# Hybrid recurrence/attention/MoE kernel: early issue of the recurrence's output matmuls over all eight PSUM banks, and part of the MoE normalisation and count-spreading DMAs moved to the GpSimd queue

A Trainium2 kernel in raw Bass, reviewed for correctness before it was run.

## The reference

~~~python
import numpy as np
import jax
import jax.numpy as jnp
def _softmax(x, axis=-1):
    return jax.nn.softmax(x, axis=axis)
def _gelu(x):
    return jax.nn.gelu(x, approximate=True)
def _silu(x):
    return jax.nn.silu(x)
def _sigmoid(x):
    return jax.nn.sigmoid(x)
def _layernorm(x, axis=-1, eps=1e-05):
    m = jnp.mean(x, axis=axis, keepdims=True)
    v = jnp.var(x, axis=axis, keepdims=True)
    return (x - m) / jnp.sqrt(v + eps)
def _scatter_add(tgt, idx, src, axis=0):
    return tgt.at[idx].add(src)
def _segment_sum(src, seg, n):
    return jax.ops.segment_sum(src, seg, n)
kernel_name = 'mk_hybrid_d1_jaxref_r8_0af0e0'
def setup_inputs(seed: int=0):
    np.random.seed(seed)
    _w = jnp.asarray
    def _L0_attn_a_setup():
        import jax, jax.numpy as jnp
        import numpy as np
        key = jax.random.key(seed)
        ks = jax.random.split(key, 8)
        B, L, DIM, INNER = (4, 512, 128, 64)
        return {'x': jax.random.normal(ks[0], (B, L, DIM), dtype=jnp.float32), 'w_a': jax.random.normal(ks[1], (2 * INNER, DIM), dtype=jnp.float32) * DIM ** (-0.5), 'w_x': jax.random.normal(ks[2], (2 * INNER, DIM), dtype=jnp.float32) * DIM ** (-0.5), 'w_out': jax.random.normal(ks[3], (DIM, INNER), dtype=jnp.float32) * INNER ** (-0.5), 'mat_v_real': jax.random.normal(ks[4], (INNER, INNER), dtype=jnp.float32), 'mat_v_imag': jax.random.normal(ks[5], (INNER, INNER), dtype=jnp.float32), 'last_hidden_real': jax.random.normal(ks[6], (INNER,), dtype=jnp.float32), 'last_hidden_imag': jax.random.normal(ks[7], (INNER,), dtype=jnp.float32)}
    _L0_attn_a_in = _L0_attn_a_setup()
    def _L0_attn_b_setup():
        import jax, jax.numpy as jnp
        import numpy as np
        B, L, E, H = (2, 512, 128, 16)
        D = E // H
        CHUNK = 32
        def _linear_attention(x, W_qkv, W_out):
            Bz, Lz, Ez = x.shape
            scale = D ** (-0.5)
            qkv = x @ W_qkv.T
            qkv = qkv.reshape(Bz, Lz, 3, H, D).transpose(2, 0, 3, 1, 4)
            q, k, v = (qkv[0], qkv[1], qkv[2])
            q = (jax.nn.elu(q) + 1.0) * scale
            k = jax.nn.elu(k) + 1.0
            nc = Lz // CHUNK
            def to_chunks(t):
                return t.reshape(Bz, H, nc, CHUNK, D).transpose(2, 0, 1, 3, 4)
            qc, kc, vc = (to_chunks(q), to_chunks(k), to_chunks(v))
            causal = jnp.tril(jnp.ones((CHUNK, CHUNK), dtype=x.dtype))
            def step(carry, inp):
                S, Z = carry
                qi, ki, vi = inp
                attn = jnp.einsum('bhld,bhmd->bhlm', qi, ki) * causal
                num = jnp.einsum('bhlm,bhme->bhle', attn, vi) + jnp.einsum('bhld,bhde->bhle', qi, S)
                den = attn.sum(-1) + jnp.einsum('bhld,bhd->bhl', qi, Z)
                S = S + jnp.einsum('bhmd,bhme->bhde', ki, vi)
                Z = Z + ki.sum(axis=2)
                return ((S, Z), (num, den))
            S0 = jnp.zeros((Bz, H, D, D), dtype=x.dtype)
            Z0 = jnp.zeros((Bz, H, D), dtype=x.dtype)
            _, (num, den) = jax.lax.scan(step, (S0, Z0), (qc, kc, vc))
            num = num.transpose(1, 2, 0, 3, 4).reshape(Bz, H, Lz, D)
            den = den.transpose(1, 2, 0, 3).reshape(Bz, H, Lz)
            den = jnp.maximum(den, 1e-06)
            out = num / den[..., None]
            out = out.transpose(0, 2, 1, 3).reshape(Bz, Lz, Ez)
            return out @ W_out.T
        key = jax.random.key(seed)
        k1, k2, k3 = jax.random.split(key, 3)
        x = jax.random.normal(k1, (B, L, E), dtype=jnp.float32)
        W_qkv = jax.random.normal(k2, (3 * E, E), dtype=jnp.float32) * 0.02
        W_out = jax.random.normal(k3, (E, E), dtype=jnp.float32) * 0.02
        return {'x': x, 'W_qkv': W_qkv, 'W_out': W_out}
    _L0_attn_b_in = _L0_attn_b_setup()
    def _L0_ffn_setup():
        import jax, jax.numpy as jnp
        import numpy as np
        import math
        B, L, D = (4, 512, 128)
        F = 512
        E = 16
        CAP_FACTOR = 1.0
        EPS = 1e-05
        key = jax.random.key(seed)
        ks = jax.random.split(key, 8)
        std = 0.02
        return {'x': jax.random.normal(ks[0], (B, L, D), dtype=jnp.float32), 'norm_weight': jnp.ones((D,), dtype=jnp.float32), 'router_weight': jax.random.normal(ks[1], (E, D), dtype=jnp.float32) * std, 'router_bias': jnp.zeros((E,), dtype=jnp.float32), 'fc1_weight': jax.random.normal(ks[2], (E, F, D), dtype=jnp.float32) * std, 'fc1_bias': jnp.zeros((E, F), dtype=jnp.float32), 'fc2_weight': jax.random.normal(ks[3], (E, D, F), dtype=jnp.float32) * std, 'fc2_bias': jnp.zeros((E, D), dtype=jnp.float32)}
    _L0_ffn_in = _L0_ffn_setup()
    _d = {'L0_attn_a_x': _L0_attn_a_in['x'], 'L0_attn_a_w_a': _L0_attn_a_in['w_a'], 'L0_attn_a_w_x': _L0_attn_a_in['w_x'], 'L0_attn_a_w_out': _L0_attn_a_in['w_out'], 'L0_attn_a_mat_v_real': _L0_attn_a_in['mat_v_real'], 'L0_attn_a_mat_v_imag': _L0_attn_a_in['mat_v_imag'], 'L0_attn_a_last_hidden_real': _L0_attn_a_in['last_hidden_real'], 'L0_attn_a_last_hidden_imag': _L0_attn_a_in['last_hidden_imag'], 'L0_attn_b_W_qkv': _L0_attn_b_in['W_qkv'], 'L0_attn_b_W_out': _L0_attn_b_in['W_out'], 'L0_ffn_norm_weight': _L0_ffn_in['norm_weight'], 'L0_ffn_router_weight': _L0_ffn_in['router_weight'], 'L0_ffn_router_bias': _L0_ffn_in['router_bias'], 'L0_ffn_fc1_weight': _L0_ffn_in['fc1_weight'], 'L0_ffn_fc1_bias': _L0_ffn_in['fc1_bias'], 'L0_ffn_fc2_weight': _L0_ffn_in['fc2_weight'], 'L0_ffn_fc2_bias': _L0_ffn_in['fc2_bias']}
    _x0 = _d['L0_attn_a_x']
    _d['L0_attn_a_x'] = jax.random.normal(jax.random.fold_in(jax.random.key(seed), 1), (2, 2048, 128), dtype=_x0.dtype)
    del _x0
    return _d
def reference(L0_attn_a_x, L0_attn_a_w_a, L0_attn_a_w_x, L0_attn_a_w_out, L0_attn_a_mat_v_real, L0_attn_a_mat_v_imag, L0_attn_a_last_hidden_real, L0_attn_a_last_hidden_imag, L0_attn_b_W_qkv, L0_attn_b_W_out, L0_ffn_norm_weight, L0_ffn_router_weight, L0_ffn_router_bias, L0_ffn_fc1_weight, L0_ffn_fc1_bias, L0_ffn_fc2_weight, L0_ffn_fc2_bias):
    def _L0_attn_a_ref(x, w_a, w_x, w_out, mat_v_real, mat_v_imag, last_hidden_real, last_hidden_imag):
        import jax, jax.numpy as jnp
        import numpy as np
        b, l, dim = x.shape
        inner = mat_v_real.shape[0]
        V = jax.lax.complex(mat_v_real, mat_v_imag)
        Vinv = jnp.linalg.inv(V)
        h0 = jax.lax.complex(last_hidden_real, last_hidden_imag)
        xf = x.astype(jnp.float32)
        a2 = (xf @ w_a.T).reshape(b, l, inner, 2)
        a_mag2 = a2[..., 0] ** 2 + a2[..., 1] ** 2
        a = jax.lax.complex(a2[..., 0], a2[..., 1]) * (jax.lax.rsqrt(a_mag2) * jax.nn.sigmoid(jnp.log(a_mag2)))
        x2 = (xf @ w_x.T).reshape(b, l, inner, 2)
        x_mag2 = x2[..., 0] ** 2 + x2[..., 1] ** 2
        xc = jax.lax.complex(x2[..., 0], x2[..., 1]) * (jax.lax.rsqrt(x_mag2) * x_mag2)
        x_roll = jnp.concatenate([jnp.broadcast_to(h0, (b, 1, inner)), xc[:, :-1]], axis=1)
        u = jnp.einsum('mn,bln->blm', Vinv, x_roll)
        def combine(c1, c2):
            a1, b1 = c1
            a2_, b2 = c2
            return (a2_ * a1, a2_ * b1 + b2)
        _, s = jax.lax.associative_scan(combine, (a, a * u), axis=1)
        h = jnp.einsum('mn,bln->blm', V, s) + xc
        return (h.real @ w_out.T).astype(x.dtype)
    def _L0_attn_b_ref(x, W_qkv, W_out):
        import jax, jax.numpy as jnp
        import numpy as np
        B, L, E, H = (2, 512, 128, 16)
        D = E // H
        CHUNK = 32
        def _linear_attention(x, W_qkv, W_out):
            Bz, Lz, Ez = x.shape
            scale = D ** (-0.5)
            qkv = x @ W_qkv.T
            qkv = qkv.reshape(Bz, Lz, 3, H, D).transpose(2, 0, 3, 1, 4)
            q, k, v = (qkv[0], qkv[1], qkv[2])
            q = (jax.nn.elu(q) + 1.0) * scale
            k = jax.nn.elu(k) + 1.0
            nc = Lz // CHUNK
            def to_chunks(t):
                return t.reshape(Bz, H, nc, CHUNK, D).transpose(2, 0, 1, 3, 4)
            qc, kc, vc = (to_chunks(q), to_chunks(k), to_chunks(v))
            causal = jnp.tril(jnp.ones((CHUNK, CHUNK), dtype=x.dtype))
            def step(carry, inp):
                S, Z = carry
                qi, ki, vi = inp
                attn = jnp.einsum('bhld,bhmd->bhlm', qi, ki) * causal
                num = jnp.einsum('bhlm,bhme->bhle', attn, vi) + jnp.einsum('bhld,bhde->bhle', qi, S)
                den = attn.sum(-1) + jnp.einsum('bhld,bhd->bhl', qi, Z)
                S = S + jnp.einsum('bhmd,bhme->bhde', ki, vi)
                Z = Z + ki.sum(axis=2)
                return ((S, Z), (num, den))
            S0 = jnp.zeros((Bz, H, D, D), dtype=x.dtype)
            Z0 = jnp.zeros((Bz, H, D), dtype=x.dtype)
            _, (num, den) = jax.lax.scan(step, (S0, Z0), (qc, kc, vc))
            num = num.transpose(1, 2, 0, 3, 4).reshape(Bz, H, Lz, D)
            den = den.transpose(1, 2, 0, 3).reshape(Bz, H, Lz)
            den = jnp.maximum(den, 1e-06)
            out = num / den[..., None]
            out = out.transpose(0, 2, 1, 3).reshape(Bz, Lz, Ez)
            return out @ W_out.T
        return _linear_attention(x, W_qkv, W_out)
    def _L0_ffn_ref(x, norm_weight, router_weight, router_bias, fc1_weight, fc1_bias, fc2_weight, fc2_bias):
        import jax, jax.numpy as jnp
        import numpy as np
        import math
        B, L, D = (4, 512, 128)
        F = 512
        E = 16
        CAP_FACTOR = 1.0
        EPS = 1e-05
        b, l, d = x.shape
        n_tokens = b * l
        n_experts = router_weight.shape[0]
        capacity = max(1, math.ceil(CAP_FACTOR * n_tokens / n_experts))
        top_k = min(capacity, n_tokens)
        xf = x.reshape(n_tokens, d)
        rms = jnp.sqrt(jnp.mean(xf * xf, axis=-1, keepdims=True) + EPS)
        xn = xf / rms * norm_weight
        logits = xn @ router_weight.T + router_bias
        probs = jax.nn.softmax(logits, axis=-1)
        _, idx = jax.lax.top_k(logits.T, top_k)
        xe = xn[idx]
        h = jnp.einsum('ecd,efd->ecf', xe, fc1_weight) + fc1_bias[:, None, :]
        h = jax.nn.gelu(h, approximate=False)
        y = jnp.einsum('ecf,edf->ecd', h, fc2_weight) + fc2_bias[:, None, :]
        gates = jnp.take_along_axis(probs.T, idx, axis=1)
        flat_idx = idx.reshape(-1)
        contrib = (y * gates[:, :, None]).reshape(-1, d)
        output = jnp.zeros((n_tokens, d), dtype=x.dtype).at[flat_idx].add(contrib)
        gate_sums = jnp.zeros((n_tokens, 1), dtype=x.dtype).at[flat_idx].add(gates.reshape(-1, 1))
        assigned = gate_sums > 0
        output = jnp.where(assigned, output / jnp.where(assigned, gate_sums, 1.0), output)
        return output.reshape(b, l, d)
    x = L0_attn_a_x
    x = x + _L0_attn_a_ref(_layernorm(x, axis=-1), L0_attn_a_w_a, L0_attn_a_w_x, L0_attn_a_w_out, L0_attn_a_mat_v_real, L0_attn_a_mat_v_imag, L0_attn_a_last_hidden_real, L0_attn_a_last_hidden_imag)
    x = x + _L0_ffn_ref(_layernorm(x, axis=-1), L0_ffn_norm_weight, L0_ffn_router_weight, L0_ffn_router_bias, L0_ffn_fc1_weight, L0_ffn_fc1_bias, L0_ffn_fc2_weight, L0_ffn_fc2_bias)
    x = x + _L0_attn_b_ref(_layernorm(x, axis=-1), L0_attn_b_W_qkv, L0_attn_b_W_out)
    x = x + _L0_ffn_ref(_layernorm(x, axis=-1), L0_ffn_norm_weight, L0_ffn_router_weight, L0_ffn_router_bias, L0_ffn_fc1_weight, L0_ffn_fc1_bias, L0_ffn_fc2_weight, L0_ffn_fc2_bias)
    return x
_drawn_inputs = setup_inputs
def setup_inputs(seed=0):
    import zlib
    import numpy as np
    out = dict(_drawn_inputs(seed))
    spreads = {'L0_ffn_norm_weight': (1.0, 0.6),
     'L0_ffn_router_bias': (0.0, 0.8),
     'L0_ffn_fc1_bias': (0.0, 0.8),
     'L0_ffn_fc2_bias': (0.0, 0.8)}
    factors = {'L0_attn_a_last_hidden_real': 8.0,
     'L0_attn_a_last_hidden_imag': 8.0,
     'L0_attn_b_W_qkv': 8.0,
     'L0_attn_b_W_out': 8.0,
     'L0_ffn_router_weight': 5.319,
     'L0_ffn_fc1_weight': 8.0,
     'L0_ffn_fc2_weight': 8.0}
    for name, (base, spread) in spreads.items():
        noise = np.random.default_rng([zlib.crc32(name.encode()), seed]).standard_normal(out[name].shape)
        drawn = base * np.exp(spread * noise) if base else spread * noise
        out[name] = jnp.asarray(drawn.astype(out[name].dtype))
    for name, factor in factors.items():
        out[name] = (out[name] * factor).astype(out[name].dtype)
    return out
~~~

## The kernel before

This version passed the check below.

Parts that the change does not touch are left out, as marked.

~~~python
from contextlib import ExitStack
import concourse.bass as bass
from concourse import mybir
F32 = mybir.dt.float32
BF16 = mybir.dt.bfloat16
F16 = mybir.dt.float16
I32 = mybir.dt.int32
U32 = mybir.dt.uint32
ALU = mybir.AluOpType
ACT = mybir.ActivationFunctionType
AX = mybir.AxisListType
P = 128
EPS = 1e-5
class Count:
    def __init__(self, engine, sem):
        self.engine, self.sem, self.n = engine, sem, 0
    def did(self, instruction):
        instruction.then_inc(self.sem, 1)
        self.n += 1
    def settle(self):
        self.engine.wait_ge(self.sem, self.n)
    def step(self, instruction):
        self.did(instruction)
        self.settle()
def build(nc, x, wa, wx, wo, vr, vi, vrT, viT, h0r, h0i, wqkvT, woutT, nw, rwT, rb, f1T, f1b, f2T, f2b, out):
    NB, LT, D = x.shape
    INNER = vr.shape[0]
    NTOK = NB * LT
    NT = NTOK // P
    TPG = 4
    NG = NT // TPG
    GW = TPG * P
    NK = LT // GW
    LEVELS = LT.bit_length() - 1
    NE = rwT.shape[1]
    NF = f1T.shape[2]
    FT = NF // P
    CAP = NTOK // NE
    TW = D + NE
    AW = D + 1
    NCH = P // NE
    tab = [nc.dram_tensor(f"tab{f}", [NTOK, TW], F32).ap() for f in range(2)]
    acc = [[nc.dram_tensor(f"acc{f}{i}", [NTOK, AW], F32).ap() for i in range(2)] for f in range(2)]
    cntd = [nc.dram_tensor(f"cntd{f}", [P, GW], F32).ap() for f in range(2)]
    with ExitStack() as ctx:
        def sb(name, shape, dt=F32):
            return ctx.enter_context(nc.sbuf_tensor(name, shape, dt))
        def sem(name):
            return ctx.enter_context(nc.semaphore(name))
        ps = ctx.enter_context(nc.psum_tensor("ps", [P, 8, GW], F32))
# ... lines 51 to 61 left out
        VV = sb("VV", [INNER, 4, INNER])
        RT = sb("RT", [P, P])
        Rm = sb("Rm", [P, P])
        XX = sb("XX", [P, 2, P])
        Zm = sb("Zm", [P, P])
        aI = sb("aI", [P, 2, P])
        BD = sb("BD", [P, 3, P])
# ... lines 69 to 76 left out
        SS = carve(2 * LT).rearrange("p (c t) -> p c t", c=2)
        XC = carve(2 * (LT + 1)).rearrange("p (c t) -> p c t", c=2)
# ... lines 79 to 83 left out
        MB = tbf[:, 3600:3600 + 3 * 2 * D].rearrange("p (i b d) -> p i b d", i=3, b=NB)
# ... lines 85 to 110 left out
        L = carve(GW)
        cnt = carve(GW)
        csg = carve(GW)
        exs = carve(GW)
        lesum = carve(2 * NE)
# ... lines 116 to 121 left out
        RX = 8
        XE = carve(RX * 2 * TW).rearrange("p (r h w) -> p r h w", r=RX, h=2)
# ... lines 124 to 128 left out
        HD = 8
        NH = D // HD
# ... lines 131 to 133 left out
        off[0] = 0
        qn, kn, Zs, Zc, On = (carve(2 * GW).rearrange("p (r t) -> p r t", r=2) for _ in range(5))
        KV = carve(3 * GW).rearrange("p (r t) -> p r t", r=3)
        ST = carve(2 * HD * GW).rearrange("p (r i t) -> p r i t", r=2, i=HD)
        exq, exk = carve(GW), carve(GW)
        rden = carve(TPG * NH)
        rd = carve(2 * GW).rearrange("p (r t e h) -> p r t e h", r=2, t=TPG, h=NH)
        WV = carve(HD * P).rearrange("p (i h a) -> p i h a", i=HD, h=NH)
        assert off[0] <= 18440
        RS = tbf[:, HD * GW:(HD + 1) * GW]
        QS = tbf[:, 0:HD * GW].rearrange("p (i t) -> p i t", i=HD)
        wb_in = sem("wb_in")
        q_prod, q_neg, q_exp, q_ready = (sem(n) for n in ("q_prod", "q_neg", "q_exp", "q_ready"))
        k_prod, k_neg, k_exp, k_ready = (sem(n) for n in ("k_prod", "k_neg", "k_exp", "k_ready"))
        v_prod, v_used, state_ready, z_ready = (sem(n) for n in ("v_prod", "v_used", "state_ready", "z_ready"))
        qz_ready, qs_ready, den_prod, rden_ready = (sem(n) for n in ("qz_ready", "qs_ready", "den_prod", "rden_ready"))
        wv_ready, rd_ready, rs_ready, rep_prod, num_prod, on_ready = (sem(n) for n in ("wv_ready", "rd_ready", "rs_ready", "rep_prod", "num_prod", "on_ready"))
        fin_prod, x3_ready, shift_ready = sem("fin_prod"), sem("x3_ready"), sem("shift_ready")
        wf_in = [sem(f"wf_in{q}") for q in range(4)]
        router_in, b2_in, fb_in = sem("router_in"), sem("b2_in"), sem("fb_in")
        zeroed, tab_stored, cnt_stored, seg_in = sem("zeroed"), sem("tab_stored"), sem("cnt_stored"), sem("seg_in")
        xe_in = [sem(f"xe_in{r}") for r in range(RX)]
        scattered = [sem(f"scattered{i}") for i in range(2)]
        acc_in = [sem(f"acc_in{g}") for g in range(NG)]
        logit_prod, logit_T, logit_ready, exp_in, exped, tab_ready = (sem(n) for n in ("logit_prod", "logit_T", "logit_ready", "exp_in", "exped", "tab_ready"))
# ... lines 159 to 164 left out
        NR = 32
        BITS = 10
        NCOUNT = NR + 2
# ... lines 168 to 173 left out
        vp_ready, root_ready = sem("vp_ready"), sem("root_ready")
        normed, transposed, xT_ready = sem("normed"), sem("transposed"), sem("xT_ready")
        nw_start, nw_sq, nw_norm, nw_Y, nw_Z, nw_X, nw_new = (sem(s) for s in ("nw_start", "nw_sq", "nw_norm", "nw_Y", "nw_Z", "nw_X", "nw_new"))
        bd_ready, mt_prod, mt_ready = sem("bd_ready"), sem("mt_prod"), sem("mt_ready")
        projected, squared, mag_ready, rooted, proj_used = (sem(s) for s in ("projected", "squared", "mag_ready", "rooted", "proj_used"))
        u_ready, u_used, s_ready = sem("u_ready"), sem("u_used"), sem("s_ready")
        lev_ready, raw_ready = sem("lev_ready"), sem("raw_ready")
        ao_ready, x1_ready = sem("ao_ready"), sem("x1_ready")
        N_WIDE, N_LAST = 18, 6
        HALVES = 2 * (N_WIDE + N_LAST)
        AT_FIRST, AT_STEP = 8, 9
        WA, WB = 3.5, 3.5 * 3.5 / 4
        block = ctx.enter_context(nc.Block())
        @block.sync
        def _(sp):
            for t, src in ((RT[0:64, 0:64], vrT), (RT[64:128, 64:128], vrT), (RT[0:64, 64:128], viT), (RT[64:128, 0:64], viT),
                           (Rm[0:64, 0:64], vr), (Rm[64:128, 64:128], vr), (Rm[0:64, 64:128], vi), (Rm[64:128, 0:64], vi)):
                sp.dma_start(t, src).then_inc(inv_in, 16)
            for g in [b * NK + k for k in range(NK) for b in range(NB)]:
                b, k = divmod(g, NK)
                sp.dma_start(xs[:, g * TPG:(g + 1) * TPG, :],
                             x[b, k * GW:(k + 1) * GW, :].rearrange("(t p) d -> p t d", p=P)).then_inc(x_in[g], 16)
            sp.dma_start(waT[:, 0:2, :], wa).then_inc(wab_in, 16)
            sp.dma_start(waT[:, 2:4, :], wx).then_inc(wab_in, 16)
            for b in range(NB):
                sp.dma_start(XC[64 * b:64 * b + 64, 0, 0:1], h0r).then_inc(h0_in, 16)
                sp.dma_start(XC[64 * b:64 * b + 64, 1, 0:1], h0i).then_inc(h0_in, 16)
            for i in range(4):
                sp.dma_start(VV[:, i, :], vr if i < 2 else vi).then_inc(wo_in, 16)
            sp.wait_ge(consts, 2)
            for b in range(NB):
                sp.dma_start(MB[64 * b:64 * b + 64, 2, b, :], wo).then_inc(wo_in, 16)
            sp.dma_start(nwc[:, :], nw).then_inc(fb_in, 16)
            sp.dma_start(b1[:, :, :], f1b).then_inc(fb_in, 16)
            for c in range(NCH):
                sp.dma_start(rbc[c * NE:(c + 1) * NE, :], rb).then_inc(fb_in, 16)
            sp.dma_start(wqkv[:, :, :], wqkvT.rearrange("d (i n) -> d i n", i=3)).then_inc(wb_in, 16)
# ... lines 211 to 218 left out
            for f in range(2):
                for g in range(NG):
                    for i in range(2):
                        sp.dma_start(acc[f][i][g * GW:(g + 1) * GW, :].rearrange("(p r) w -> p (r w)", r=TPG), zero
                                     ).then_inc(zeroed, 16)
            def feed(f):
                sp.wait_ge(x1_ready if f == 0 else x3_ready, NG)
                sp.dma_start(b2[:, :, :], f2b.partition_broadcast(P)).then_inc(b2_in, 16)
                sp.wait_ge(tab_ready, f + 1)
                for q in range(4):
                    t = slice(8 * q, 8 * q + 8)
                    sp.dma_start(tab[f][q * 1024:(q + 1) * 1024, :].rearrange("(t p) w -> p t w", p=P), tb[:, t, :]
                                 ).then_inc(tab_stored, 16)
                sp.wait_ge(cnt_ready, f + 1)
                sp.dma_start(cntd[f][:, :], cnt).then_inc(cnt_stored, 16)
                sp.wait_ge(cnt_stored, 16 * (f + 1))
                for c in range(NCH):
                    sp.dma_start(csg[c * NE:(c + 1) * NE, :].rearrange("q (e t) -> q e t", e=NE),
                                 cntd[f][c * NE:(c + 1) * NE, :].rearrange("e (q t) -> q e t", q=NE)).then_inc(seg_in, 16)
                for i in range(2):
                    sp.wait_ge(scattered[i], 32 * NE // 2 * (f + 1))
                for g in range(NG):
                    for i, to in enumerate((tb[:, g * TPG:(g + 1) * TPG, 0:AW], acc1[:, g * TPG:(g + 1) * TPG, :])):
                        sp.dma_start(to, acc[f][i][g * GW:(g + 1) * GW, :].rearrange("(t p) w -> p t w", p=P)
                                     ).then_inc(acc_in[g], 16)
            feed(0)
            feed(1)
            for g in range(NG):
                b, k = divmod(g, NK)
                sp.wait_ge(x_ready, NG + g + 1)
                sp.dma_start(out[b, k * GW:(k + 1) * GW, :].rearrange("(t p) d -> p t d", p=P),
                             xs[:, g * TPG:(g + 1) * TPG, :]).then_inc(stored, 16)
            sp.wait_ge(stored, 16 * NG)
        @block.gpsimd
        def _(pool):
            G = Count(pool, gstep)
# ... lines 255 to 260 left out
            pool.memset(zero, 0.0)
            pool.memset(MB, 0.0)
            pool.memset(rwp[:, :, :], 0.0).then_inc(consts, 1)
            pool.wait_ge(consts, 2)
# ... lines 265 to 270 left out
            G.step(pool.iota(scol[:, :], [[P, 2]], base=0, channel_multiplier=1, allow_small_or_imprecise_dtypes=True))
            for d in range(-(NCH - 1), NCH):
                G.step(pool.affine_select(out=same[:, :], in_=same[:, :], compare_op=ALU.not_equal, fill=1.0, base=-NE * d,
                                          pattern=[[-1, P]], channel_multiplier=1))
            G.did(pool.tensor_scalar(big[:, :], same[:, :], 2.0 ** 114, None, ALU.mult))
            G.did(pool.memset(cf[:, 1:2], -(CAP - 0.5) / NCH))
            G.did(pool.affine_select(out=before[:, :], in_=same[:, :], compare_op=ALU.is_gt, fill=0.0, base=0,
                                     pattern=[[1, P]], channel_multiplier=-1))
# ... lines 279 to 289 left out
            pool.tensor_copy(tk[:, 12:14], ones[:, 0:2]).then_inc(consts, 1)
            pool.wait_ge(proj_used, NK)
            pool.wait_ge(projected, NK)
            lo = 0
            A = av
            for lv in range(1, LEVELS):
                n = LT >> lv
                B = lev[:, :, lo:lo + n]
                lo += n
                t1 = xT[:, 0:2 * n].rearrange("p (c t) -> p c t", c=2)
                t2 = xT[:, 2 * n:4 * n].rearrange("p (c t) -> p c t", c=2)
                even, odd = A[:, :, 0::2], A[:, :, 1::2]
                G.did(pool.tensor_tensor(t1, odd[:, 0:1, :].to_broadcast([P, 2, n]), even, ALU.mult))
                G.step(pool.tensor_tensor(t2, odd[:, 1:2, :].to_broadcast([P, 2, n]), even, ALU.mult))
                pool.tensor_tensor(B[:, 0, :], t1[:, 0, :], t2[:, 1, :], ALU.subtract).then_inc(lev_ready, 1)
                pool.tensor_tensor(B[:, 1, :], t1[:, 1, :], t2[:, 0, :], ALU.add).then_inc(lev_ready, 1)
                pool.wait_ge(lev_ready, 2 * lv)
                A = B
            def feed(f):
                pool.wait_ge(tab_stored, 16 * 4 * (f + 1))
                pool.wait_ge(zeroed, 16 * NG * 4)
                def gather(e):
                    if e == 0:
                        pool.wait_ge(idx_ready, f + 1)
                    if e >= RX:
                        pool.wait_ge(y_ready, f * NE + e - RX + 1)
                    for h in range(2):
                        i = h * NE + e
                        pool.indirect_dma_start(out=XE[:, e % RX, h, :], out_offset=None, in_=tab[f],
                                                in_offset=bass.IndirectOffsetOnAxis(ap=idx[:, i:i + 1], axis=0)
                                                ).then_inc(xe_in[e % RX], 16)
                for e in range(RX - 1):
                    gather(e)
# ... lines 323 to 333 left out
                for g in range(NG):
                    t = slice(g * TPG, (g + 1) * TPG)
                    pool.wait_ge(acc_in[g], 32 * (f + 1))
                    pool.tensor_tensor(tb[:, t, 0:AW], tb[:, t, 0:AW], acc1[:, t, :], ALU.add).then_inc(acc_sum, 1)
            feed(0)
            for n in range(NG):
# ... lines 340 to 352 left out
        def _(act):
            act.wait_ge(inv_in, 16 * 8)
            nc.scalar.activation(Zm[:, :], Rm[:, :], ACT.Square, accum_out=nrm[:, 0:1]).then_inc(nw_sq, 1)
            def root(run):
                act.wait_ge(vp_ready, run + 1)
                nc.scalar.activation(s_rt, s_vp, ACT.Sqrt).then_inc(root_ready, 1)
            def keep_xT(run, n, g):
                act.wait_ge(transposed, run * NG + n + 1)
                nc.scalar.activation(xT[:, g * GW:(g + 1) * GW], ps[:, 6 + n % 2, :], ACT.Copy).then_inc(xT_ready, 1)
            done = [0]
            def inverse(upto):
                while done[0] < min(upto, HALVES):
# ... lines 365 to 368 left out
                    else:
                        act.wait_ge(nw_X, i + 1)
                        nc.scalar.activation(XX[:, :, :].rearrange("p a b -> p (a b)"), ps[:, 4, 0:2 * P], ACT.Copy,
                                             scale=WB if i < N_WIDE else 1.0).then_inc(nw_new, 1)
                    done[0] += 1
            inverse(AT_FIRST - 2)
            root(0)
            def squares(k, at):
                inverse(at + 5)
                act.wait_ge(projected, k + 1)
# ... lines 379 to 386 left out
                nc.scalar.activation(av[:, :, k * GW:(k + 1) * GW], ps[:, 0:2, :], ACT.Copy)
                nc.scalar.activation(XC[:, :, 1 + k * GW:1 + (k + 1) * GW], ps[:, 2:4, :], ACT.Copy).then_inc(raw_ready, 1)
                inverse(at + 8)
                act.wait_ge(mag_ready, k + 1)
# ... lines 391 to 400 left out
            def feed(f):
                run = 1 + 2 * f
                root(run)
                act.wait_ge(fb_in, 16 * (2 + NCH))
                for n in range(NG):
                    act.wait_ge(transposed, run * NG + n + 1)
                    nc.scalar.activation(xT[:, n * GW:(n + 1) * GW], ps[:, 6 + n % 2, :], ACT.Copy, scale=nwc[:, 0:1]
                                         ).then_inc(xT_ready, 1)
# ... lines 409 to 430 left out
            def norm(n):
                if n >= 2:
                    act.wait_ge(transposed, 2 * NG + n - 1)
                for t in range(TPG):
                    j = n * TPG + t
                    last = nc.scalar.activation(stage[:, (n % 2) * TPG + t, :], xs[:, j, :], ACT.Identity,
                                                scale=s_r[:, j:j + 1], bias=s_d[:, j:j + 1])
                last.then_inc(normed, 1)
            act.wait_ge(shift_ready, 1)
            norm(0)
# ... lines 441 to 475 left out
                if n >= 2:
                    keep_spread(n - 2)
                if n >= 1:
                    spread(n - 1)
            keep_spread(NG - 2)
            spread(NG - 1)
            keep_spread(NG - 1)
            feed(1)
        @block.tensor
        def _(pe):
            pe.wait_ge(consts, 1)
            def transposes(run, n, tiles):
                pe.wait_ge(normed, run * NG + n + 1)
                if run * NG + n >= 2:
                    pe.wait_ge(xT_ready, run * NG + n - 1)
                for t in range(TPG):
                    last = nc.tensor.transpose(ps[:, 6 + n % 2, t * P:(t + 1) * P], tiles(t), ident[:, :])
                last.then_inc(transposed, 1)
            pe.wait_ge(nw_sq, 1)
            nc.tensor.matmul(ps[:, 5, 0:1], ones[:, :], nrm[:, 0:1], start=True, stop=True).then_inc(nw_norm, 1)
            pe.wait_ge(nw_start, 1)
            done = [0]
            def inverse(upto):
                while done[0] < min(upto, HALVES):
                    i, half = divmod(done[0], 2)
                    if half == 0:
                        nc.tensor.matmul(ps[:, 5, 0:P], ident[:, :], aI[:, 0 if i < N_WIDE else 1, :], start=True, stop=False)
                        pe.wait_ge(nw_new, i + 1)
                        nc.tensor.matmul(ps[:, 5, 0:P], RT[:, :], XX[:, 0, :], start=False, stop=True).then_inc(nw_Y, 1)
                    else:
                        pe.wait_ge(nw_Z, i + 1)
                        nc.tensor.matmul(ps[:, 4, 0:P], XX[:, 1, :], Zm[:, :], start=True, stop=True)
                        nc.tensor.matmul(ps[:, 4, P:2 * P], Zm[:, :], XX[:, 1, :], start=True, stop=True).then_inc(nw_X, 1)
                    done[0] += 1
            for k in range(NK):
                at = AT_FIRST + AT_STEP * k
                for b in range(NB):
                    inverse(at + b)
                    if k == 0 and b == 0:
                        pe.wait_ge(wab_in, 32)
                    transposes(0, 2 * k + b, lambda t: stage[:, b * TPG + t, :])
                inverse(at + 3)
                for b in range(NB):
                    pe.wait_ge(xT_ready, 2 * k + b + 1)
                if k >= 1:
                    pe.wait_ge(raw_ready, k)
                for q in range(4):
                    if q == 2:
                        inverse(at + 5)
                    for b in range(NB):
                        last = nc.tensor.matmul(ps[64 * b:64 * b + 64, q, :], waT[:, q, :],
                                                xT[:, (b * NK + k) * GW:(b * NK + k + 1) * GW], start=True, stop=True)
                last.then_inc(projected, 1)
            pe.wait_ge(wo_in, 16 * (2 + 4))
            pe.wait_ge(xT_ready, NG)
            nc.tensor.matmul(ps[:, 6, 0:D], VV[:, 0:2, :].rearrange("p a b -> p (a b)"), MB[0:64, 2, 0, :], start=True, stop=True)
            nc.tensor.matmul(ps[:, 6, D:2 * D], VV[:, 2:4, :].rearrange("p a b -> p (a b)"), MB[0:64, 2, 0, :],
                             start=True, stop=True).then_inc(mt_prod, 1)
            inverse(HALVES)
            pe.wait_ge(bd_ready, 1)
            pe.wait_ge(h0_in, 16 * 4)
            pe.wait_ge(mt_ready, 1)
            for k in range(NK):
                bank = 4 + 2 * (k % 2)
                if k >= 2:
                    pe.wait_ge(u_used, k - 1)
                pe.wait_ge(proj_used, k + 1)
                xr, xi = XC[:, 0, k * GW:(k + 1) * GW], XC[:, 1, k * GW:(k + 1) * GW]
                nc.tensor.matmul(ps[:, bank, :], BD[:, 0, :], xr, start=True, stop=False)
                nc.tensor.matmul(ps[:, bank, :], BD[:, 2, :], xi, start=False, stop=True)
                nc.tensor.matmul(ps[:, bank + 1, :], BD[:, 1, :], xr, start=True, stop=False)
                nc.tensor.matmul(ps[:, bank + 1, :], BD[:, 0, :], xi, start=False, stop=True).then_inc(u_ready, 1)
            for n in range(2 * NK):
                pe.wait_ge(s_ready, 1 if n < NK else 2)
                if n >= 4:
                    pe.wait_ge(x1_ready, n - 3)
                for t in range(2):
                    at = (2 * n + t) * P
                    for i, lhs in enumerate((SS[:, 0, at:at + P], SS[:, 1, at:at + P], XC[:, 0, at + 1:at + 1 + P])):
                        last = nc.tensor.matmul(ps[:, n % 4, t * 2 * D:(t + 1) * 2 * D], lhs,
                                                MB[:, i, :, :].rearrange("p b d -> p (b d)"), start=(i == 0), stop=(i == 2))
                last.then_inc(ao_ready, 1)
            def feed(f):
                run = 1 + 2 * f
                for n in range(NG):
                    transposes(run, n, lambda t: tb[:, n * TPG + t, 0:D])
                pe.wait_ge(router_in, 32)
                pe.wait_ge(xT_ready, run * NG + NG)
                for i in range(2):
                    for c in range(4):
                        g = 2 * c + i
                        last = nc.tensor.matmul(ps[32 * c:32 * c + 32, 0, :], rwp[:, i, :], xT[:, g * GW:(g + 1) * GW],
                                                start=(i == 0), stop=(i == 1), skip_group_check=True)
                last.then_inc(logit_prod, 1)
                pe.wait_ge(logit_ready, f + 1)
# ... lines 571 to 573 left out
                def total(k):
                    if isinstance(k, int) and k == 0:
                        pe.wait_ge(counted, f * NCOUNT + 1)
                    else:
                        pe.wait_ge(cand_ready, k + f * NR)
                    nc.tensor.matmul(ps[:, 2, 0:1], big[:, :], cf[:, 1:2], start=True, stop=False)
# ... lines 580 to 625 left out
                    if e >= 1:
                        m = e - 1
                        pe.wait_ge(h_ready, n)
                        if n - 1 >= 2:
                            pe.wait_ge(y_ready, n - 2)
                        for h in range(2):
                            for t in range(FT):
                                last = nc.tensor.matmul(ps[:, 6 + m % 2, h * P:(h + 1) * P], hT[:, m % 2, t, h * P:(h + 1) * P],
                                                        f2w[:, m, t, :], start=(t == 0), stop=(t == FT - 1))
                        last.then_inc(y_prod, 1)
            feed(0)
            def to_xT(m):
                pe.wait_ge(normed, 2 * NG + m + 1)
                pe.wait_ge(x_ready, NG)
                if m >= 1:
                    pe.wait_ge(k_ready, m)
                for t in range(TPG):
                    last = nc.tensor.transpose(ps[:, 5, t * P:(t + 1) * P], stage[:, (m % 2) * TPG + t, :], ident[:, :])
                last.then_inc(transposed, 1)
            def project_q(m):
                pe.wait_ge(xT_ready, 2 * NG + m + 1)
                if m >= 1:
                    pe.wait_ge(q_ready, m)
                if m >= 2:
                    pe.wait_ge(rden_ready, m - 1)
# ... lines 651 to 661 left out
            def numerator(n, i):
                pe.wait_ge(qs_ready, n * HD + 4 * i + 4)
                if i == 0 and n >= 1:
                    pe.wait_ge(on_ready, n)
                for j in range(4):
                    last = nc.tensor.matmul(ps[32 * j:32 * j + 32, 4, :], sel[:, i, :], QS[:, 4 * i + j, :],
                                            start=(i == 0), stop=(i == 1), skip_group_check=True)
                last.then_inc(num_prod, 1)
            def denominator(n):
# ... lines 671 to 713 left out
        def _(dve):
            V = Count(dve, dstep)
# ... lines 716 to 723 left out
            def stats(g):
                for t in range(TPG):
                    V.did(nc.vector.bn_stats(bst[:, g * TPG + t, :], xs[:, g * TPG + t, :]))
            def scales(run, mul, eps, between=lambda: None):
                V.settle()
                V.did(tt(s_d, bst[:, :, 1], bst[:, :, 4], ALU.subtract))
# ... lines 730 to 735 left out
                between()
                dve.wait_ge(root_ready, run + 1)
                V.step(nc.vector.reciprocal(s_r, s_rt))
                V.step(tt(s_q, s_r, s_r, ALU.mult))
                V.step(tt(s_q, s_q, s_vp, ALU.mult))
                V.step(nc.vector.tensor_scalar(s_q, s_q, -0.5, 1.5, ALU.mult, ALU.add))
                V.step(tt(s_r, s_r, s_q, ALU.mult))
            def normalise(run, n, g, dst):
                for t in range(TPG):
                    j = g * TPG + t
                    last = nc.vector.tensor_scalar(dst(t), xs[:, j, :], s_mean[:, j:j + 1], s_r[:, j:j + 1],
                                                   ALU.subtract, ALU.mult)
                last.then_inc(normed, 1)
            dve.wait_ge(inv_in, 16 * 8)
            dve.wait_ge(nw_sq, 1)
# ... lines 751 to 775 left out
            def coefficients(k):
# ... lines 777 to 783 left out
                dve.wait_ge(rooted, k + 1)
                dve.wait_ge(raw_ready, k + 1)
                X = XC[:, :, 1 + k * GW:1 + (k + 1) * GW]
                V.did(tt(X, X, rt2[:, 1:2, :].to_broadcast([P, 2, GW]), ALU.mult))
                V.step(tt(rec, rec, rt2[:, 0, :], ALU.mult))
                A = av[:, :, k * GW:(k + 1) * GW]
# ... lines 790 to 808 left out
            def times(cr, ci, n, q, o, add_to):
                t1, t2 = T1[:, :, 0:n], T2[:, :, 0:n]
                V.did(tt(t1, cr.to_broadcast([P, 2, n]), q, ALU.mult))
                V.step(tt(t2, ci.to_broadcast([P, 2, n]), q, ALU.mult))
                to = t1 if add_to else o
                if add_to:
                    V.did(tt(t1[:, 0, :], t1[:, 0, :], t2[:, 1, :], ALU.subtract))
                    V.step(tt(t1[:, 1, :], t1[:, 1, :], t2[:, 0, :], ALU.add))
                    V.step(tt(o, o, t1, ALU.add))
                else:
                    V.did(tt(to[:, 0, :], t1[:, 0, :], t2[:, 1, :], ALU.subtract))
                    V.step(tt(to[:, 1, :], t1[:, 1, :], t2[:, 0, :], ALU.add))
            for k in range(NK):
                H = GW // 2
# ... lines 823 to 825 left out
                U = ps[:, 4 + 2 * (k % 2):6 + 2 * (k % 2), :]
                times(av[:, 0:1, e], av[:, 1:2, e], H, U[:, :, 0::2], SS[:, :, e], False)
                v = mag[:, :, 0:H]
                tt(v, SS[:, :, e], U[:, :, 1::2], ALU.add).then_inc(u_used, 1)
                dve.wait_ge(u_used, k + 1)
                times(av[:, 0:1, o], av[:, 1:2, o], H, v, SS[:, :, o], False)
            lv_at = [0] * (LEVELS + 1)
            for lv in range(2, LEVELS):
                lv_at[lv] = lv_at[lv - 1] + (LT >> (lv - 1))
            for lv in range(1, LEVELS):
                s, n = 1 << lv, LT >> (lv + 1)
                dve.wait_ge(lev_ready, 2 * lv)
                A = lev[:, :, lv_at[lv]:lv_at[lv] + 2 * n]
                for c0 in range(0, n, GW):
                    w = min(GW, n - c0)
                    q = SS[:, :, s - 1 + c0 * 2 * s::2 * s][:, :, 0:w]
                    o = SS[:, :, 2 * s - 1 + c0 * 2 * s::2 * s][:, :, 0:w]
                    times(A[:, 0:1, 2 * c0 + 1::2][:, :, 0:w], A[:, 1:2, 2 * c0 + 1::2][:, :, 0:w], w, q, o, True)
            for lv in range(LEVELS - 2, -1, -1):
                s, n = 1 << lv, (LT >> (lv + 1)) - 1
                A = lev[:, :, lv_at[lv]:lv_at[lv] + 2 * (n + 1)] if lv else av
                for c0 in range(0, n, GW):
                    w = min(GW, n - c0)
                    q = SS[:, :, 2 * s - 1 + c0 * 2 * s::2 * s][:, :, 0:w]
                    o = SS[:, :, 3 * s - 1 + c0 * 2 * s::2 * s][:, :, 0:w]
                    times(A[:, 0:1, 2 * c0 + 2::2][:, :, 0:w], A[:, 1:2, 2 * c0 + 2::2][:, :, 0:w], w, q, o, True)
                    if lv == 0:
                        nc.vector.tensor_copy(nrm[:, 3:4], nrm[:, 2:3]).then_inc(s_ready, 1)
            for n in range(2 * NK):
                dve.wait_ge(ao_ready, n + 1)
                row = xs[:, :, :].rearrange("p (b j) d -> p b j d", b=NB)[:, :, 2 * n:2 * n + 2, :]
                tt(row, row, ps[:, n % 4, :].rearrange("p (t b d) -> p b t d", t=2, b=NB), ALU.add).then_inc(x1_ready, 1)
                dve.wait_ge(x1_ready, n + 1)
                for j in (2 * n, 2 * n + 1, NT // 2 + 2 * n, NT // 2 + 2 * n + 1):
                    V.did(nc.vector.bn_stats(bst[:, j, :], xs[:, j, :]))
            def feed(f):
                run = 1 + 2 * f
                scales(run, 1.0 + EPS, EPS * EPS)
                dve.wait_ge(zeroed, 16 * NG * 4)
                for g in range(NG):
                    normalise(run, g, g, lambda t: tb[:, g * TPG + t, 0:D])
                dve.wait_ge(logit_prod, f + 1)
                ts(L, ps[:, 0, :], rbc[:, 0:1], None, ALU.add).then_inc(logit_ready, 1)
                dve.wait_ge(logit_T, f + 1)
                lt = ps[:, 1, :].rearrange("p (t e) -> p t e", e=NE)
                ex = exs.rearrange("p (t e) -> p t e", e=NE)
                def over(v):
                    return v.rearrange("p (t e) -> p t e", e=1).to_broadcast([P, NT, NE])
                V.step(nc.vector.tensor_reduce(smx, lt, AX.X, ALU.max))
                tt(ex, lt, over(smx), ALU.subtract).then_inc(exp_in, 1)
                cand, neg, thr, lo, hi, hit, miss, pos = (tku[:, i:i + 1] for i in range(8))
                M = cand
# ... lines 878 to 886 left out
                for q in range(TPG):
                    prob = tt(tb[:, q::TPG, D:TW], ex[:, q * NCH:(q + 1) * NCH, :], over(smx)[:, q * NCH:(q + 1) * NCH, :], ALU.mult)
                prob.then_inc(tab_ready, 1)
                dve.wait_ge(totalled, base + 1)
# ... lines 891 to 920 left out
                T = thr.bitcast(F32)
# ... lines 922 to 924 left out
                V.did(nc.vector.tensor_tensor_scan(cnt, eq, eq, 0.0, ALU.add, ALU.max))
                dve.wait_ge(totalled, base + NR + 1)
                need = tk[:, 8:9]
                V.step(ts(need, ps[:, 2, 1:2], -1.0, float(CAP), ALU.mult, ALU.add))
                V.step(tt(need, need, ps[:, 2, 2:3], ALU.subtract))
                V.step(stt(eq, cnt, need, eq, ALU.is_le, ALU.mult))
                stt(gt, eq, 0.0, gt, ALU.add, ALU.add, accum_out=cn[:, 3:4]).then_inc(counted, 1)
                dve.wait_ge(counted, base + NR + 2)
                dve.wait_ge(totalled, base + NR + 2)
                V.step(nc.vector.tensor_copy(tk[:, 9:10], ps[:, 2, 3:4]))
                nc.vector.tensor_tensor_scan(cnt, gt, gt, tk[:, 9:10], ALU.add, ALU.max).then_inc(cnt_ready, 1)
                V.did(nc.vector.memset(cd16.rearrange("p (e t) -> p e t", e=NE)[:, :, 31:32], 1.0))
                dve.wait_ge(seg_in, 16 * NCH * (f + 1))
                nc.vector.tensor_copy(cs16, csg).then_inc(seg16, 1)
                for e in range(NE):
                    last = ts(G16[:, e, :], srow[:, :], csg[:, 32 * e + 31:32 * e + 32], None, ALU.is_lt)
                last.then_inc(onehot, 1)
                dve.wait_ge(slots_ready, f + 1)
                lev3 = G16.rearrange("p e s -> p (e s)")[:, 0:2 * NE * 31].rearrange("p (h t) -> p h t", h=2 * NE)
                for h in range(2):
                    V.did(ts(lev3[:, h * NE:(h + 1) * NE, :], ps[:, 4 + h, :].rearrange("p (e t) -> p e t", e=NE)[:, :, 0:31],
                             scol[:, h:h + 1], None, ALU.is_le))
                V.settle()
                V.step(nc.vector.tensor_reduce(lesum, lev3, AX.X, ALU.add))
                col = ps[:, 4:6, :].rearrange("p h (e t) -> p (h e) t", e=NE)[:, :, 31:32]
# ... lines 950 to 974 left out
                def sum_rows(g):
                    t = slice(g * TPG, (g + 1) * TPG)
                    dve.wait_ge(acc_sum, f * NG + g + 1)
                    gs = tb[:, t, D:AW].rearrange("p t a -> p (t a)")
                    V.step(stt(rinv[:, t], gs, 0.0, gs, ALU.is_equal, ALU.add))
                    nc.vector.reciprocal(rinv[:, t], rinv[:, t]).then_inc(rinv_ready, 1)
                sum_rows(0)
                for g in range(NG):
# ... lines 983 to 985 left out
                    dve.wait_ge(scaled, f * NG + g + 1)
                    tt(xs[:, t, :], xs[:, t, :], tb[:, t, 0:D], ALU.add).then_inc(x_ready, 1)
                    if f == 0:
                        dve.wait_ge(x_ready, g + 1)
# ... lines 990 to 1036 left out
            def add_out(n):
                dve.wait_ge(fin_prod, n + 1)
                row = xs[:, n * TPG:(n + 1) * TPG, :].rearrange("p t d -> p (t d)")
                tt(row, row, ps[:, 7, :], ALU.add).then_inc(x3_ready, 1)
                dve.wait_ge(x3_ready, n + 1)
                stats(n)
# ... lines 1043 to 1065 left out
def kernel(**inputs):
# ... lines 1067 to 1071 left out
    E, F, _ = i["ffn_fc1_weight"].shape
# ... lines 1073 to 1091 left out
    args = {k: nc.dram_tensor(f"in_{k}", v.shape, mybir.dt.from_np(v.dtype), kind="ExternalInput").ap() for k, v in arrays.items()}
    args["out"] = nc.dram_tensor("out_0", arrays["x"].shape, F32, kind="ExternalOutput").ap()
# ... lines 1094 to 1097 left out
~~~

## The change

The change takes work off the critical path around the scan and the router. The output projection's `XC` term, ready before the scan ends, is issued early into all eight PSUM banks, and the two `SS` terms are added once `s_ready` arrives. In each MoE layer GpSimd normalises the last token group while VectorE does the other seven, and three of the eight count-spreading DMAs are issued from the GpSimd queue beside SP's five. Semaphore bases move to `NORMED`, and `normed_pool` and `seg_in_pool` carry the new handoffs.

~~~diff
--- before.py
+++ after.py
@@ -142,8 +142,11 @@
         assert off[0] <= 18440
         RS = tbf[:, HD * GW:(HD + 1) * GW]
         QS = tbf[:, 0:HD * GW].rearrange("p (i t) -> p i t", i=HD)
         wb_in = sem("wb_in")
+        ND = 7
+        NORMED = (0, NG, NG + ND, 2 * NG + ND)
+        normed_pool, seg_in_pool = sem("normed_pool"), sem("seg_in_pool")
         q_prod, q_neg, q_exp, q_ready = (sem(n) for n in ("q_prod", "q_neg", "q_exp", "q_ready"))
         k_prod, k_neg, k_exp, k_ready = (sem(n) for n in ("k_prod", "k_neg", "k_exp", "k_ready"))
         v_prod, v_used, state_ready, z_ready = (sem(n) for n in ("v_prod", "v_used", "state_ready", "z_ready"))
         qz_ready, qs_ready, den_prod, rden_ready = (sem(n) for n in ("qz_ready", "qs_ready", "den_prod", "rden_ready"))
@@ -183,8 +186,12 @@
         HALVES = 2 * (N_WIDE + N_LAST)
         AT_FIRST, AT_STEP = 8, 9
         WA, WB = 3.5, 3.5 * 3.5 / 4
         block = ctx.enter_context(nc.Block())
+        NSP = 5
+        def spread_counts(queue, f, c, done):
+            queue.dma_start(csg[c * NE:(c + 1) * NE, :].rearrange("q (e t) -> q e t", e=NE),
+                            cntd[f][c * NE:(c + 1) * NE, :].rearrange("e (q t) -> q e t", q=NE)).then_inc(done, 16)
         @block.sync
         def _(sp):
             for t, src in ((RT[0:64, 0:64], vrT), (RT[64:128, 64:128], vrT), (RT[0:64, 64:128], viT), (RT[64:128, 0:64], viT),
                            (Rm[0:64, 0:64], vr), (Rm[64:128, 64:128], vr), (Rm[0:64, 64:128], vi), (Rm[64:128, 0:64], vi)):
@@ -231,11 +238,10 @@
                                  ).then_inc(tab_stored, 16)
                 sp.wait_ge(cnt_ready, f + 1)
                 sp.dma_start(cntd[f][:, :], cnt).then_inc(cnt_stored, 16)
                 sp.wait_ge(cnt_stored, 16 * (f + 1))
-                for c in range(NCH):
-                    sp.dma_start(csg[c * NE:(c + 1) * NE, :].rearrange("q (e t) -> q e t", e=NE),
-                                 cntd[f][c * NE:(c + 1) * NE, :].rearrange("e (q t) -> q e t", q=NE)).then_inc(seg_in, 16)
+                for c in range(NSP):
+                    spread_counts(sp, f, c, seg_in)
                 for i in range(2):
                     sp.wait_ge(scattered[i], 32 * NE // 2 * (f + 1))
                 for g in range(NG):
                     for i, to in enumerate((tb[:, g * TPG:(g + 1) * TPG, 0:AW], acc1[:, g * TPG:(g + 1) * TPG, :])):
@@ -305,10 +311,19 @@
                 pool.tensor_tensor(B[:, 1, :], t1[:, 1, :], t2[:, 0, :], ALU.add).then_inc(lev_ready, 1)
                 pool.wait_ge(lev_ready, 2 * lv)
                 A = B
             def feed(f):
+                pool.wait_ge(zeroed, 16 * NG * 4)
+                pool.wait_ge(normed, NORMED[1 + 2 * f] + 1)
+                for g in range(ND, NG):
+                    for j in range(g * TPG, (g + 1) * TPG):
+                        last = pool.tensor_scalar(tb[:, j, 0:D], xs[:, j, :], s_mean[:, j:j + 1], s_r[:, j:j + 1],
+                                                  ALU.subtract, ALU.mult)
+                    last.then_inc(normed_pool, 1)
+                pool.wait_ge(cnt_stored, 16 * (f + 1))
+                for c in range(NSP, NCH):
+                    spread_counts(pool, f, c, seg_in_pool)
                 pool.wait_ge(tab_stored, 16 * 4 * (f + 1))
-                pool.wait_ge(zeroed, 16 * NG * 4)
                 def gather(e):
                     if e == 0:
                         pool.wait_ge(idx_ready, f + 1)
                     if e >= RX:
@@ -484,9 +499,12 @@
         @block.tensor
         def _(pe):
             pe.wait_ge(consts, 1)
             def transposes(run, n, tiles):
-                pe.wait_ge(normed, run * NG + n + 1)
+                if run % 2 and n >= ND:
+                    pe.wait_ge(normed_pool, (run // 2) * (NG - ND) + n - ND + 1)
+                else:
+                    pe.wait_ge(normed, NORMED[run] + n + 1)
                 if run * NG + n >= 2:
                     pe.wait_ge(xT_ready, run * NG + n - 1)
                 for t in range(TPG):
                     last = nc.tensor.transpose(ps[:, 6 + n % 2, t * P:(t + 1) * P], tiles(t), ident[:, :])
@@ -544,17 +562,23 @@
                 nc.tensor.matmul(ps[:, bank, :], BD[:, 0, :], xr, start=True, stop=False)
                 nc.tensor.matmul(ps[:, bank, :], BD[:, 2, :], xi, start=False, stop=True)
                 nc.tensor.matmul(ps[:, bank + 1, :], BD[:, 1, :], xr, start=True, stop=False)
                 nc.tensor.matmul(ps[:, bank + 1, :], BD[:, 0, :], xi, start=False, stop=True).then_inc(u_ready, 1)
+            pe.wait_ge(u_used, NK)
+            pe.wait_ge(raw_ready, NK)
+            def way_out(n, t, i, lhs):
+                return nc.tensor.matmul(ps[:, n, t * 2 * D:(t + 1) * 2 * D], lhs, MB[:, i, :, :].rearrange("p b d -> p (b d)"),
+                                        start=(i == 2), stop=(i == 1), skip_group_check=True)
+            for n in range(2 * NK):
+                for t in range(2):
+                    at = (2 * n + t) * P + 1
+                    way_out(n, t, 2, XC[:, 0, at:at + P])
             for n in range(2 * NK):
                 pe.wait_ge(s_ready, 1 if n < NK else 2)
-                if n >= 4:
-                    pe.wait_ge(x1_ready, n - 3)
                 for t in range(2):
                     at = (2 * n + t) * P
-                    for i, lhs in enumerate((SS[:, 0, at:at + P], SS[:, 1, at:at + P], XC[:, 0, at + 1:at + 1 + P])):
-                        last = nc.tensor.matmul(ps[:, n % 4, t * 2 * D:(t + 1) * 2 * D], lhs,
-                                                MB[:, i, :, :].rearrange("p b d -> p (b d)"), start=(i == 0), stop=(i == 2))
+                    for i in range(2):
+                        last = way_out(n, t, i, SS[:, i, at:at + P])
                 last.then_inc(ao_ready, 1)
             def feed(f):
                 run = 1 + 2 * f
                 for n in range(NG):
@@ -634,9 +658,9 @@
                                                         f2w[:, m, t, :], start=(t == 0), stop=(t == FT - 1))
                         last.then_inc(y_prod, 1)
             feed(0)
             def to_xT(m):
-                pe.wait_ge(normed, 2 * NG + m + 1)
+                pe.wait_ge(normed, NORMED[2] + m + 1)
                 pe.wait_ge(x_ready, NG)
                 if m >= 1:
                     pe.wait_ge(k_ready, m)
                 for t in range(TPG):
@@ -853,17 +877,17 @@
                         nc.vector.tensor_copy(nrm[:, 3:4], nrm[:, 2:3]).then_inc(s_ready, 1)
             for n in range(2 * NK):
                 dve.wait_ge(ao_ready, n + 1)
                 row = xs[:, :, :].rearrange("p (b j) d -> p b j d", b=NB)[:, :, 2 * n:2 * n + 2, :]
-                tt(row, row, ps[:, n % 4, :].rearrange("p (t b d) -> p b t d", t=2, b=NB), ALU.add).then_inc(x1_ready, 1)
+                tt(row, row, ps[:, n, :].rearrange("p (t b d) -> p b t d", t=2, b=NB), ALU.add).then_inc(x1_ready, 1)
                 dve.wait_ge(x1_ready, n + 1)
                 for j in (2 * n, 2 * n + 1, NT // 2 + 2 * n, NT // 2 + 2 * n + 1):
                     V.did(nc.vector.bn_stats(bst[:, j, :], xs[:, j, :]))
             def feed(f):
                 run = 1 + 2 * f
                 scales(run, 1.0 + EPS, EPS * EPS)
                 dve.wait_ge(zeroed, 16 * NG * 4)
-                for g in range(NG):
+                for g in range(ND):
                     normalise(run, g, g, lambda t: tb[:, g * TPG + t, 0:D])
                 dve.wait_ge(logit_prod, f + 1)
                 ts(L, ps[:, 0, :], rbc[:, 0:1], None, ALU.add).then_inc(logit_ready, 1)
                 dve.wait_ge(logit_T, f + 1)
@@ -933,9 +957,10 @@
                 dve.wait_ge(totalled, base + NR + 2)
                 V.step(nc.vector.tensor_copy(tk[:, 9:10], ps[:, 2, 3:4]))
                 nc.vector.tensor_tensor_scan(cnt, gt, gt, tk[:, 9:10], ALU.add, ALU.max).then_inc(cnt_ready, 1)
                 V.did(nc.vector.memset(cd16.rearrange("p (e t) -> p e t", e=NE)[:, :, 31:32], 1.0))
-                dve.wait_ge(seg_in, 16 * NCH * (f + 1))
+                dve.wait_ge(seg_in, 16 * NSP * (f + 1))
+                dve.wait_ge(seg_in_pool, 16 * (NCH - NSP) * (f + 1))
                 nc.vector.tensor_copy(cs16, csg).then_inc(seg16, 1)
                 for e in range(NE):
                     last = ts(G16[:, e, :], srow[:, :], csg[:, 32 * e + 31:32 * e + 32], None, ALU.is_lt)
                 last.then_inc(onehot, 1)
~~~

## The check

The check is the build for the chip, then a run in the instruction-level simulator with its race detector on. The run must end, and the outputs must be finite and agree with the reference within bounds. The ways it can end:

A. it passes
B. a data race: two accesses to the same memory (SBUF, PSUM or DRAM) that nothing orders, a PSUM bank conflict among them
C. a semaphore race: a wait that different increments can meet, or an increment or clear that is not ordered with a wait and can change what the wait sees
D. deadlock or hang: instructions wait on each other for ever, whether the build finds the cycle, the simulator stops, or the run times out
E. NaN or inf turns up in an output or on the way
F. wrong values: finite, but they differ from the reference by more than the check allows
G. a read of memory that was never written or still holds another tile's data, or an access out of bounds
H. the build refuses the kernel: no space, an operand or instruction that the hardware rules do not allow, or a check of the builder such as low-precision accumulation
I. the chip stops the program with an error

## The review, before the run

Sizes: NTOK=4096, NG=8, GW=512, NK=4, D=128, NCH=8.

**PSUM accumulation in `way_out`.** This is the place that deserves the least trust. Each bank n holds two groups, t=0 in columns 0:256 and t=1 in columns 256:512. Both cover all 128 partitions, so they share one 2 KiB bank and all four quadrants. The old loop ran t=0 through start, middle and stop before t=1 started.

The new first loop issues `way_out(n, 0, 2, ...)` and then `way_out(n, 1, 2, ...)`, both with `start=(i == 2)`, so both are True. The Trainium skill's PSUM page says a start matmul clears the written-bits of the whole bank in the quadrants it writes, while leaving the data. Tracing bank n:
- t=0, XC: bits cleared, columns 0:256 written, their bits set.
- t=1, XC: all bits of the bank cleared, columns 256:512 written, only their bits set.
- t=0, SS real, start=False: bits of 0:256 are clear, so it overwrites and the XC product is lost.
- t=0, SS imaginary: bits are set, so it adds.
- t=1, both SS terms: bits are set, so both add correctly.

Half of all tokens therefore get Re(V·s)·w_out without Re(xc)·w_out. `skip_group_check=True` silences the simulator's check that would object to two open groups. The four-way logits matmuls also use that flag, but their outputs lie in different 32-partition quadrants, which are independent.

Size of the loss: components of x2 have about unit variance and xc = x2·|x2|, so the real part has variance about 4. With w_out scaled by INNER^-0.5, the missing term has a standard deviation of about 2 per element, against a residual input of about 1. It then reaches the router's top-k choice. The result is finite and far outside rounding.

**Bank reuse.** Banks 4–7 held U, and `pe.wait_ge(u_used, NK)` follows VectorE's last read. Banks 0–3 held projections, and `raw_ready` NK plus the earlier `proj_used` waits cover those readers. VectorE reads bank n only after `ao_ready` n+1. The later transposes into banks 6 and 7 wait for normed ≥ 9, which follows all the x1 adds. Safe.

**XC and MB early.** XC is final at `proj_used` NK, and its columns end at 2049 = LT+1. MB is covered by `wo_in` and `mt_ready`. Safe.

**normed counts.** Increments per run are 8, 7, 8, 7, so the bases are 0, 8, 15, 23, as in `NORMED`. PE's `normed_pool` waits are 1 and then 2, with one increment per layer. GpSimd waits for 9 and 24, each the first VectorE normalise of that layer, after `s_mean` and `s_r` are final. Safe.

**tb group 7.** It spans words 4032–4608 of `tbf` and overlaps MB (3600–4368) in layer 0, and QS and RS in layer 1. The normed wait follows all `ao_ready` reads in layer 0 and the `fin_prod` results in layer 1. VectorE's `zeroed` wait protects the zero source. SP's table store follows `tab_ready`, which depends through `logit_prod` and the transposes on `normed_pool`. Safe.

**csg.** SP adds 5×16 and GpSimd 3×16 per layer, and both totals are waited for. The row blocks are disjoint. GpSimd waits for `cnt_stored` before reading `cntd`. The second-layer overwrite is behind `cnt_ready`, so earlier reads are finished. Safe.

**Deadlock.** GpSimd needs the first VectorE normalise, PE then needs `normed_pool`, and VectorE then needs logits. GpSimd's later `cnt_stored` wait comes after it has released PE. No cycle.

**Build.** GpSimd `tensor_scalar` with two fp32 pointer scalars on SBUF is ordinary. Only two semaphores are added.

Chances: A 8%, B 3%, C 1%, D 2%, E 1%, F 81%, G 1%, H 2%, I 1%.

Forecast: F

## The result

The version gave wrong values.

~~~text
output 0 (2, 2048, 128): relative error 1.819e-01 (under 2e-2 is asked for); farthest at (1, 1309, 38): 10.717150688171387 for 60.31257247924805
~~~

## The repair

A later version passed the same check. Against the failing version:

~~~diff
--- before.py
+++ after.py
@@ -561,19 +561,19 @@
                 xr, xi = XC[:, 0, k * GW:(k + 1) * GW], XC[:, 1, k * GW:(k + 1) * GW]
                 nc.tensor.matmul(ps[:, bank, :], BD[:, 0, :], xr, start=True, stop=False)
                 nc.tensor.matmul(ps[:, bank, :], BD[:, 2, :], xi, start=False, stop=True)
                 nc.tensor.matmul(ps[:, bank + 1, :], BD[:, 1, :], xr, start=True, stop=False)
                 nc.tensor.matmul(ps[:, bank + 1, :], BD[:, 0, :], xi, start=False, stop=True).then_inc(u_ready, 1)
             pe.wait_ge(u_used, NK)
             pe.wait_ge(raw_ready, NK)
             def way_out(n, t, i, lhs):
                 return nc.tensor.matmul(ps[:, n, t * 2 * D:(t + 1) * 2 * D], lhs, MB[:, i, :, :].rearrange("p b d -> p (b d)"),
-                                        start=(i == 2), stop=(i == 1), skip_group_check=True)
+                                        start=(i == 2 and t == 0), stop=(i == 1), skip_group_check=True)
             for n in range(2 * NK):
                 for t in range(2):
                     at = (2 * n + t) * P + 1
                     way_out(n, t, 2, XC[:, 0, at:at + P])
             for n in range(2 * NK):
                 pe.wait_ge(s_ready, 1 if n < NK else 2)
                 for t in range(2):
                     at = (2 * n + t) * P
                     for i in range(2):
~~~

## Why

The fault is in `way_out`, in the flag `start=(i == 2)`. For every bank n the first new loop calls it twice with i=2: for t=0 on columns 0:256 and for t=1 on columns 256:512. Both calls therefore carry `start=True`.

Both outputs are `ps[:, n, ...]` over all 128 partitions, so they share one bank of 512 fp32 columns and all four quadrants. The Trainium skill's PSUM page says that a start matmul clears the written-bits of the whole bank in the quadrants it touches and leaves the data. The later non-start matmul then overwrites where a bit is clear and adds where it is set.

Order of events in bank n, all on the tensor engine:

1. t=0, `XC`, start: all bits cleared, columns 0:256 written, their bits set.
2. t=1, `XC`, start: all bits of the bank cleared, including those of 0:256. Columns 256:512 written, their bits set.
3. t=0, `SS[:, 0]`, no start: the bits of 0:256 are clear, so the product replaces the `XC` product.
4. t=0, `SS[:, 1]`: bits now set, so it adds.
5. t=1, both `SS` terms: bits set, so they add as intended.

The even tile of each pair, in both batches, thus loses its `XC` term. Half of the tokens enter the residual sum without it. All these matmuls are on one engine, and VectorE reads bank n only after `ao_ready`. None of these accesses is unordered, and the failure shows only as values.

The old loop also used a start for each t in one bank. It ran t=0 through all three terms before t=1 began, so the second clear came after the first sum was complete. Splitting the `XC` term from the `SS` terms put the second start inside the first group.

The message fits. The farthest token, 1309, lies in tile 10 (1309 = 10·128 + 29), which is n=5, t=0, a tile that lost its term. This is only support. Two MoE layers and the linear attention follow, so errors also reach other tokens. The relative error of 1.819e-01 cannot be derived from the printed code alone.

The repair changes one expression: `start=(i == 2 and t == 0)`. Now, of the output matmuls in each bank, only the first issued clears the bits. The t=1 `XC` matmul finds its own columns clear and overwrites them. The bits of 0:256 stay set, so all four `SS` matmuls add. The two groups use disjoint columns, which this idiom needs, and t=0 is issued before t=1 in the loop.

This cures the fault. `skip_group_check=True` stands in both versions, so the repair silences no further check. The repair leaves the GpSimd normalisation, `NORMED`, `normed_pool`, `seg_in_pool` and the split of `spread_counts` as they were, and the repaired version passed with them. They did not cause the failure.

Not settled: how much of the final error comes from the missing term directly, and how much from changed top-k choices or from attention.

## On a chip

Yes, a chip would give the same kind of wrong sums, with no error raised. The skill's PSUM page reports this as measured on trn2: a second start in a shared bank and quadrant makes the first group's next non-start matmul overwrite its partial sum. This version was not run on a chip.

## The review in hindsight

The review was right. The deciding step was to follow the written-bits of one bank through the two `XC` matmuls and the four `SS` matmuls in issue order, noting "Both cover all 128 partitions, so they share one 2 KiB bank and all four quadrants". It also contrasted the four-way logits matmuls, which use the same `skip_group_check=True` but whose outputs lie in different quadrants.

Its size estimate, a missing term with a standard deviation of about 2, is enough to rule out a rounding-level difference.

One claim cannot be checked from the printed code: "It spans words 4032–4608 of `tbf`" places `tb` inside `tbf` as fact, although the line that defines `tb` is left out above. Group 7 of a buffer with rows of 144 words does span 4032 to 4608 of that buffer, but the overlap with `MB` rests on the line not shown. It did not affect the forecast.

## What to carry to other kernels

When one term of an accumulation is moved earlier, list the matmuls of each PSUM bank in their new issue order and track the written-bits of every column range. Two groups with disjoint columns in one bank and quadrant can each use start only if the first is finished before the second begins. Once they are open together, start may stand only on the first matmul issued in that bank and quadrant. A skipped group check leaves that tracking to the reader.
